# Latent attention with rotary embedding plus shared and routed expert feed-forward

A Trainium2 kernel in raw Bass, and a series of changes to it. Each change is traced through the code, then its result is given.

The kernel normalises the input, computes router weights and adds the shared and routed expert outputs to `acc`, into which the attention output is added as well. Attention runs over 64 groups: the tensor queue computes scores, transposes, value products and output projections in PSUM, the vector queue takes row maxima and turns part of the probabilities, and the scalar queue applies `Exp` and evacuates PSUM. The sync and scalar queues start the DMAs that stack rotated queries and keys into `qk` and exchange transposed blocks into `fastT`, while the Pool engine rotates pieces and adds scaled heads to `acc`. Products trail the slow transposes by `LAG = 4` groups and the projection by one more, and rings such as `slowT`, `oT` and `scaled` hold two or more groups at once. Each engine's instruction stream is written out by hand, and counting semaphores order the engines against one another.

## The inputs

The reference program's inputs, by name, type and shape:

~~~text
L0_attn_x: float32 [2, 1024, 128]
L0_attn_wq: float32 [1024, 128]
L0_attn_w_kv_down: float32 [64, 128]
L0_attn_w_k_up: float32 [1024, 64]
L0_attn_w_v_up: float32 [1024, 64]
L0_attn_wo: float32 [128, 1024]
L0_ffn_gate_weight: float32 [16, 128]
L0_ffn_expert_up: float32 [16, 128, 64]
L0_ffn_expert_down: float32 [16, 64, 128]
L0_ffn_shared_up: float32 [128, 256]
L0_ffn_shared_down: float32 [256, 128]
~~~

## The kernel

This version passes the check below.

~~~python
from contextlib import ExitStack
import numpy as np
import concourse.bass as bass
from concourse import mybir
f32 = mybir.dt.float32
f32r = mybir.dt.float32r
bf16 = mybir.dt.bfloat16
ALU = mybir.AluOpType
ACT = mybir.ActivationFunctionType
AX = mybir.AxisListType
P = 128
B, S, D = 2, 1024, 128
HEADS, HD, LAT = 16, 64, 64
TILES = B * S // P
QB = S // P
QUADS = HEADS // 4
UNITS = B * QUADS
HALF = HD // 2
E, EI, SI = 16, 64, 256
CH = (E * EI + SI) // P
ECH = E * EI // P
GROUPS, TOPG, TOPK = 4, 2, 4
SCALING = 2.5
EPS = 1e-5
TB = 512
LONG, SHORT = [7, 6, 5, 4], [0, 1, 2, 3]
RING = 8
LAG = 4
SLOTS = LAG + 1
PAIRS = 2
GRPS = 4 * PAIRS * UNITS
FAST = 5
SLOW = 4
def unit_of(k):
    return k // 8
def pair_of(k):
    return k % 8 // 4
def blocks_of(k, r):
    return (LONG if r < 2 else SHORT)[k % 4] + 1
def ring_col(k, r):
    return k % RING * 4 + r
QW = S // 4
PIECES = 8
EARLY = [6, 5]
LATER = sum(EARLY)
def early_pieces(w, k):
    return [sum(EARLY[:w]) + k] if k < EARLY[w] else []
def pieces_at(k):
    return [k + LATER] if 0 <= k < PIECES * UNITS - LATER else []
def quarter(e):
    return slice(e % 4 * QW, e % 4 * QW + QW)
def rope_bank(e):
    return 6 + e % 2 if e < LATER else 7
PAD = E // 2
BLOCKS = B * S // TB
PASSES, PASS_CH, DOWN_LAG = B * S // (2 * TB), 2 * ECH, 2
STACK = 16 * 4
SWAPS = 16 * 16
def block_kernel(nc, x, wq, w_down, w_kup, w_vup, wo, gate, e_up, e_down, s_up, s_down,
                 c_rope, c_ident, c_mask, c_sel, c_lower, out):
    ctx = ExitStack()
    with ctx:
        def sb(name, shape, dt, into=ctx):
            return into.enter_context(nc.sbuf_tensor(name, shape, dt))
        def sem(name):
            return ctx.enter_context(nc.semaphore(name))
        acc = sb("acc", [P, TILES, P], f32)
        rope = sb("rope", [P, 2, S], f32)
        xT = sb("xT", [P, B * S], f32)
        lT = sb("lT", [P, B * S], f32r)
        wqT = sb("wqT", [P, 2 * QUADS, P], f32)
        wkT = sb("wkT", [P, 2 * QUADS, 2, P], f32r)
        lat = sb("lat", [P, TILES, LAT], f32)
        mix = sb("mix", [P, HEADS // 2, P], f32)
        ident = sb("ident", [P, P], f32)
        identb = sb("identb", [P, P], bf16)
        mask = sb("mask", [P, S], bf16)
        prod = sb("prod", [P, 2, 2, 2, QW], f32)
        negmax = sb("negmax", [P, 4 * RING], f32)
        den = sb("den", [P, 4 * RING], f32)
        rden = sb("rden", [P, 4 * RING], f32)
        roped0 = sb("roped0", [P, 2, 2, S], f32)
        qk = [sb(f"qk{p}", [P, 2, S], f32) for p in range(PAIRS)]
        first = ExitStack()
        with first:
            xn = sb("xn", [P, TILES, P], f32, first)
            wq_raw = sb("wq_raw", [P, 2 * QUADS, D], f32, first)
            wo_raw = sb("wo_raw", [P, HEADS // 2, P], f32, first)
        roped = [roped0, sb("roped1", [P, 2, 2, S], f32)]
        early = ExitStack()
        with early:
            hid_shared = sb("hid_shared", [P, 2, CH - ECH, TB], f32, early)
            shared_out = sb("shared_out", [P, TILES, P], f32, early)
            top8 = sb("top8", [P, TILES, 8], f32, early)
            prefix = sb("prefix", [P, 2, TILES, PAD + E], f32, early)
            wk_raw = sb("wk_raw", [P, 2 * QUADS, 2, LAT], f32, early)
            wv_raw = sb("wv_raw", [P, HEADS // 2, LAT], f32, early)
            woT = sb("woT", [P, HEADS // 2, P], f32, early)
            comb3 = sb("comb3", [P, TILES, P], bf16, early)
            sel_raw = sb("sel_raw", [P, ECH * P], f32, early)
            lower = sb("lower", [P, E, E], f32, early)
            mask_raw = sb("mask_raw", [P, P], f32, early)
            gate_raw = sb("gate_raw", [E, D], f32, early)
            tokenT = sb("tokenT", [P, LAT + E], f32, early)
            wd_raw = sb("wd_raw", [P, D], f32, early)
            wdT = sb("wdT", [P, P], f32, early)
            stats = sb("stats", [P, TILES, 6], f32, early)
            mv = sb("mv", [P, TILES, 2], f32, early)
            std = sb("std", [P, 4, TILES], f32, early)
            route = sb("route", [P, 8, TILES * E], f32, early)
            hid = sb("hid", [P, ECH, TB], f32, early)
            up = sb("up", [P, CH * P], f32, early)
            down = sb("down", [P, CH, P], f32, early)
            sel = sb("sel", [P, ECH, P], bf16, early)
            cT = sb("cT", [P, B * S], bf16, early)
        prob_l = [[sb(f"prob_l{s}{a}", [P, S], f32) for a in range(2)] for s in range(2)]
        prob_s = [[sb(f"prob_s{s}{a}", [P, TB], f32) for a in range(2)] for s in range(2)]
        zig = [sb(f"zig{s}", [P, 4, 2, 2, FAST, 32], f32) for s in range(2)]
        fastT = [sb(f"fastT{s}", [P, 4, 2, 2, FAST, 32], f32) for s in range(2)]
        slowT = [sb(f"slowT{s}", [P, 2, SLOW, P], f32) for s in range(SLOTS)]
        oT = [sb(f"oT{s}", [P, 2 * P], f32) for s in range(2)]
        scaled = [sb(f"scaled{s}", [P, 2, 2, P], f32) for s in range(2)]
        ps = ctx.enter_context(nc.psum_tensor("ps", [P, 8, TB], f32))
        def long_ps(a):
            return ps[:, 2 * a:2 * a + 2, :].rearrange("p a n -> p (a n)")
        def row_ps(k, r):
            width = blocks_of(k, r) * P
            return long_ps(r)[:, 0:width] if r < 2 else ps[:, r - 2, 0:width]
        def row_sb(k, r):
            return (prob_l if r < 2 else prob_s)[k % 2][r % 2][:, 0:blocks_of(k, r) * P]
        def slow_blocks(k):
            return [(0, kb) for kb in range(FAST, blocks_of(k, 0))] + [(2, kb) for kb in range(blocks_of(k, 2))]
        def halves(bank, t):
            return ps[:, bank, :].rearrange("p (g h t j) -> p t g h j", g=2, h=4, t=2)[:, t]
        def quad_rows(weights, t):
            return weights.rearrange("p (g t) (h j) -> p t g h j", t=2, h=4)[:, t]
        in_ident, in_consts, in_small, in_wq, in_wk, in_wv, in_rope, in_exp = map(
            sem, "in_ident in_consts in_small in_wq in_wk in_wv in_rope in_exp".split())
        in_x = [sem("in_x0"), sem("in_x1")]
        zeroed, ln_var, ln_std, ln_done, dve_own = map(sem, "zeroed ln_var ln_std ln_done dve_own".split())
        wk_twice, consts_cast, first_pe, first_act, first_dve = map(
            sem, "wk_twice consts_cast first_pe first_act first_dve".split())
        comb_done, combT_pe, combT_done = map(sem, "comb_done combT_pe combT_done".split())
        up_pe, silu_act, gated, down_pe, added, shared_up, shared_act, shared_down, shared_out_done = map(
            sem, "up_pe silu_act gated down_pe added shared_up shared_act shared_down shared_out_done".split())
        long_done, short_done, max_done, exp_done, rden_done = map(
            sem, "long_done short_done max_done exp_done rden_done".split())
        slow_pe, slow_act, zig_done, pv_done, o_done, proj_pe, scaled_done, ad_done = map(
            sem, "slow_pe slow_act zig_done pv_done o_done proj_pe scaled_done ad_done".split())
        rope_pe, rope_dve, rot_done, stored = map(sem, "rope_pe rope_dve rot_done stored".split())
        in_fast = [sem("in_fast0"), sem("in_fast1")]
        in_qk = [sem("in_qk0"), sem("in_qk1")]
        block = ctx.enter_context(nc.Block())
        @block.sync
        def _(sp):
            x_tiles = x.rearrange("b (i p) d -> p (b i) d", p=P)
            for half in range(2):
                tiles = slice(QB * half, QB * half + QB)
                sp.dma_start(acc[:, tiles, :], x_tiles[:, tiles, :]).then_inc(in_x[half], 16)
            sp.dma_start(wk_raw[:, :, 0, :], w_kup.rearrange("(c p) l -> p c l", p=P)).then_inc(in_wk, 16)
            sp.dma_start(lower[:], c_lower).then_inc(in_consts, 16)
            sp.dma_start(mask_raw[:], c_mask).then_inc(in_consts, 16)
            sp.dma_start(sel_raw[:], c_sel).then_inc(in_consts, 16)
            sp.dma_start(down[:, 0:ECH, :], e_down.rearrange("(c f) i h -> (f i) c h", f=2)).then_inc(in_exp, 16)
            sp.dma_start(down[:, ECH:, :], s_down.rearrange("(c p) h -> p c h", p=P)).then_inc(in_exp, 16)
            sp.dma_start(up[:, E * EI:], s_up).then_inc(in_exp, 16)
            sp.dma_start(up[:, 0:E * EI].rearrange("p (e i) -> p e i", i=EI),
                         e_up.rearrange("e h i -> h e i")).then_inc(in_exp, 16)
            sp.dma_start(rope[:], c_rope).then_inc(in_rope, 16)
            def stack(n, p):
                for a in range(2):
                    for t in range(2):
                        head, at = 2 * p + a, HD * a + HALF * t
                        sp.dma_start(qk[p][at:at + HALF, :, :],
                                     roped[n % 2][HALF * head:HALF * head + HALF, :, t, :]).then_inc(in_qk[p], 16)
            def exchange(j):
                s = j % 2
                sp.wait_ge(zig_done, 4 * j + 4)
                if j >= 2:
                    sp.wait_ge(pv_done, 2 * (j - 1))
                for turn_ in range(4):
                    for qi in range(4):
                        ki = (qi + turn_) % 4
                        sp.dma_start(fastT[s][32 * ki:32 * ki + 32, qi],
                                     zig[s][32 * qi:32 * qi + 32, ki]).then_inc(in_fast[s], 16)
            sp.wait_ge(rot_done, PIECES)
            for p in range(PAIRS):
                stack(0, p)
            out_tiles = out.rearrange("b (i p) d -> p (b i) d", p=P)
            for k in range(-1, GRPS):
                if k >= 0 and k % 2:
                    exchange(k // 2)
                if k == GRPS // 2 + LAG + 3:
                    sp.wait_ge(ad_done, GRPS)
                    sp.dma_start(out_tiles[:, 0:QB, :], acc[:, 0:QB, :]).then_inc(stored, 16)
            sp.wait_ge(ad_done, 2 * GRPS)
            sp.dma_start(out_tiles[:, QB:, :], acc[:, QB:, :]).then_inc(stored, 16)
            for p in range(PAIRS):
                sp.wait_ge(in_qk[p], STACK * UNITS)
            sp.wait_ge(stored, 32)
        @block.tensor
        def _(pe):
            def done(ins):
                ins.then_inc(first_pe, 1)
            pe.wait_ge(in_ident, 16)
            pe.wait_ge(in_small, 16 * 3)
            nc.tensor.transpose(ps[:, 0, 0:P], wd_raw[:], ident[:])
            done(nc.tensor.transpose(ps[:, 0, P:P + E], gate_raw[:], ident[0:E, 0:E]))
            pe.wait_ge(in_wq, 16)
            for half in range(2):
                for c in range(4):
                    last = nc.tensor.transpose(ps[:, 1 + half, c * P:(c + 1) * P], wq_raw[:, 4 * half + c, :], ident[:])
                done(last)
            pe.wait_ge(wk_twice, 1)
            for half in range(2):
                for c in range(4):
                    last = nc.tensor.transpose(ps[:, 3 + half, c * P:(c + 1) * P],
                                               wk_raw[:, 4 * half + c, :, :].rearrange("p a l -> p (a l)"), ident[:])
                done(last)
            for b, bank in enumerate((7, 0, 1, 2)):
                pe.wait_ge(ln_done, 4 * (b + 1))
                if b:
                    pe.wait_ge(first_act, b)
                for c in range(4):
                    last = nc.tensor.transpose(ps[:, bank, c * P:(c + 1) * P], xn[:, 4 * b + c, :], ident[:])
                done(last)
            pe.wait_ge(first_act, 9)
            pe.wait_ge(first_dve, 2)
            for i in range(TILES):
                last = nc.tensor.matmul(ps[:, 3 + i // 4, i % 4 * (LAT + E):(i % 4 + 1) * (LAT + E)],
                                        xT[:, i * P:(i + 1) * P], tokenT[:], start=True, stop=True)
            done(last)
            for c, bank in enumerate((7, 0, 1, 2)):
                done(nc.tensor.matmul(ps[:, bank, :], wdT[:], xT[:, c * TB:(c + 1) * TB], start=True, stop=True))
            pe.wait_ge(first_act, 11)
            pe.wait_ge(in_wv, 16 * 2)
            for half in range(2):
                for c in range(4):
                    last = nc.tensor.transpose(ps[:, 5 + half, c * P:(c + 1) * P], wo_raw[:, 4 * half + c, :], ident[:])
                done(last)
            for half in range(2):
                pe.wait_ge(first_act, 16 + half)
                for c in range(4):
                    for a in range(2):
                        rows = slice(HD * a, HD * a + HD)
                        last = nc.tensor.matmul(ps[rows, 3 + half, c * P:(c + 1) * P], wv_raw[rows, 4 * half + c, :],
                                                woT[rows, 4 * half + c, :], start=True, stop=True)
                done(last)
            def rotary(e):
                n, z = e // PIECES, e % PIECES
                tokens = bass.ds(n // QUADS * S + z % 4 * QW, QW)
                for t in range(2):
                    to = ps[:, rope_bank(e), t * QW:(t + 1) * QW]
                    w = 2 * (n % QUADS) + t
                    if z < 4:
                        last = nc.tensor.matmul(to, wqT[:, w, :], xT[:, tokens], start=True, stop=True)
                    else:
                        nc.tensor.matmul(to, wkT[:, w, 0, :], lT[:, tokens], start=True, stop=False)
                        last = nc.tensor.matmul(to, wkT[:, w, 1, :], lT[:, tokens], start=False, stop=True)
                last.then_inc(rope_pe, 1)
            pe.wait_ge(in_exp, 64)
            for b in range(BLOCKS + 1):
                for c in range(CH - ECH):
                    if b == BLOCKS:
                        break
                    if b == 0:
                        pe.wait_ge(first_act, 17)
                    else:
                        pe.wait_ge(shared_act, 2 * b + c - 1)
                    nc.tensor.matmul(ps[:, 5 + c, :], up[:, (ECH + c) * P:(ECH + c + 1) * P],
                                     xT[:, b * TB:(b + 1) * TB], start=True, stop=True).then_inc(shared_up, 1)
                if b == 0:
                    continue
                pe.wait_ge(shared_act, 2 * b)
                if b == BLOCKS:
                    pe.wait_ge(consts_cast, 3)
                    pe.wait_ge(comb_done, 1)
                    for i in range(TILES):
                        bank = ps[:, 5 + i // 8, :].bitcast(bf16)
                        last = nc.tensor.transpose(bank[:, i % 8 * P:(i % 8 + 1) * P], comb3[:, i, :], identb[:])
                    last.then_inc(combT_pe, 1)
                if b <= 2:
                    pe.wait_ge(first_act, 17 + b)
                else:
                    pe.wait_ge(shared_out_done, b - 2)
                for i in range(TB // P):
                    for c in range(CH - ECH):
                        last = nc.tensor.matmul(ps[:, 3 + (b - 1) % 2, i * P:(i + 1) * P],
                                                hid_shared[:, (b - 1) % 2, c, i * P:(i + 1) * P],
                                                down[:, ECH + c, :], start=(c == 0), stop=(c == CH - ECH - 1))
                last.then_inc(shared_down, 1)
            pe.wait_ge(first_dve, 6)
            pe.wait_ge(combT_done, 1)
            pe.wait_ge(shared_out_done, BLOCKS)
            def scores(k, r, chunk):
                p, width = pair_of(k), blocks_of(k, r) * P
                rows = slice(width - P, width)
                lo, hi = chunk * TB, min(chunk * TB + TB, width)
                ended = hi == width
                for a in range(2):
                    half = slice(HD * a, HD * a + HD)
                    to = long_ps(a)[:, lo:hi] if r == 0 else ps[:, a, lo:hi]
                    mm = nc.tensor.matmul(to, qk[p][half, 0, rows], qk[p][half, 1, lo:hi], start=True, stop=True)
                    if ended:
                        mm.then_inc(long_done if r == 0 else short_done, 1)
            def long_scores(k):
                if k:
                    pe.wait_ge(max_done, 4 * k)
                if k % 4 == 0:
                    pe.wait_ge(in_qk[pair_of(k)], STACK * (unit_of(k) + 1))
                for chunk in range(2):
                    scores(k, 0, chunk)
            def short_scores(k):
                pe.wait_ge(max_done, 4 * k + 2)
                scores(k, 2, 0)
            def turn_slow(k):
                pe.wait_ge(exp_done, 4 * k + 4)
                if k:
                    pe.wait_ge(slow_act, 2 * k)
                else:
                    pe.wait_ge(added, 2 * BLOCKS)
                for a in range(2):
                    for n, (r, kb) in enumerate(slow_blocks(k)):
                        last = nc.tensor.transpose(ps[:, 4 + a, n * P:(n + 1) * P],
                                                   row_sb(k, r + a)[:, kb * P:(kb + 1) * P], ident[:])
                    last.then_inc(slow_pe, 1)
            def products(k):
                s, first = k // 2 % 2, QB * (unit_of(k) // QUADS)
                pe.wait_ge(slow_act, 2 * k + 2)
                pe.wait_ge(in_fast[s], SWAPS * (k // 4 + 1))
                if k:
                    pe.wait_ge(scaled_done, 4 * k)
                turned = [(0, kb, None) for kb in range(FAST)] + [(r, kb, n) for n, (r, kb) in enumerate(slow_blocks(k))]
                for at, (r, kb, n) in enumerate(turned):
                    for a in range(2):
                        to = ps[HD * a:HD * a + HD, 6, (r // 2) * P:(r // 2 + 1) * P]
                        probs = fastT[s][:, :, k % 2, a, kb, :] if n is None else slowT[k % SLOTS][:, a, n, :]
                        last = nc.tensor.matmul(to, lat[:, first + kb, :], probs, start=(at == 0),
                                                stop=(at == len(turned) - 1))
                last.then_inc(pv_done, 1)
            def project(k):
                m0 = unit_of(k) % QUADS * 2 + pair_of(k)
                pe.wait_ge(o_done, k + 1)
                pe.wait_ge(rope_dve, min(k + LAG + 1 + LATER, PIECES * UNITS))
                for c in range(2):
                    for a in range(2):
                        half = slice(HD * a, HD * a + HD)
                        last = nc.tensor.matmul(ps[:, 7 - a, c * P:(c + 1) * P],
                                                oT[k % 2][half, c * P:(c + 1) * P], mix[half, m0, :],
                                                start=True, stop=True)
                        if c == 1:
                            last.then_inc(proj_pe, 1)
            for w in range(PASSES):
                for k in range(PASS_CH + DOWN_LAG):
                    if k < PASS_CH:
                        c = k % ECH
                        cols = bass.ds(w * (2 * TB) + k // ECH * TB, TB)
                        if k >= 2:
                            pe.wait_ge(gated, w * PASS_CH + k - 1)
                        elif w:
                            pe.wait_ge(gated, w * PASS_CH)
                        nc.tensor.matmul(ps[:, k % 2, :], up[:, c * P:(c + 1) * P], xT[:, cols],
                                         start=True, stop=True)
                        nc.tensor.matmul(ps[:, 2 + k % 2, :], sel[:, c, :], cT[:, cols],
                                         start=True, stop=True).then_inc(up_pe, 1)
                    if w == PASSES - 1 and k == PASS_CH:
                        pe.wait_ge(gated, PASSES * PASS_CH)
                        long_scores(0)
                    for e in early_pieces(w, k):
                        if e >= 2:
                            pe.wait_ge(rope_dve, e - 1)
                        rotary(e)
                    d = k - DOWN_LAG
                    if d >= 0:
                        c = d % ECH
                        pe.wait_ge(gated, w * PASS_CH + d + 1)
                        if d == 0:
                            pe.wait_ge(added, w * 2 + BLOCKS)
                        for i in range(TB // P):
                            last = nc.tensor.matmul(ps[:, 4 + d // ECH, i * P:(i + 1) * P],
                                                    hid[:, c, i * P:(i + 1) * P], down[:, c, :],
                                                    start=(c == 0 and i == 0), stop=(c == ECH - 1 and i == TB // P - 1))
                        last.then_inc(down_pe, 1)
            for k in range(-1, GRPS + LAG + 1):
                if 0 <= k and k + 1 < GRPS:
                    long_scores(k + 1)
                if k >= LAG + 1:
                    project(k - LAG - 1)
                if 0 <= k < GRPS:
                    turn_slow(k)
                for e in pieces_at(k):
                    if k >= LAG + 1:
                        pe.wait_ge(scaled_done, 4 * (k - LAG - 1) + 2)
                    pe.wait_ge(rope_dve, e)
                    rotary(e)
                if k + 1 < GRPS:
                    short_scores(k + 1)
                if LAG <= k < GRPS + LAG:
                    products(k - LAG)
        @block.scalar
        def _(act):
            def copy(dst, src, scale=1.0):
                return nc.scalar.activation(dst, src, ACT.Copy, scale=scale)
            def copied(ins):
                ins.then_inc(first_act, 1)
            def bank4(bank):
                return ps[:, bank, :].rearrange("p (c n) -> p c n", c=4)
            act.dma_start(ident[:], c_ident).then_inc(in_ident, 16)
            for half in range(2):
                act.dma_start(wd_raw[LAT * half:LAT * half + LAT, :], w_down).then_inc(in_small, 16)
            act.dma_start(gate_raw[:], gate).then_inc(in_small, 16)
            act.dma_start(wq_raw[:], wq.rearrange("(c p) d -> p c d", p=P)).then_inc(in_wq, 16)
            act.dma_start(wo_raw[:].rearrange("p c r -> p (c r)"), wo).then_inc(in_wv, 16)
            act.dma_start(wv_raw[:], w_vup.rearrange("(c p) l -> p c l", p=P)).then_inc(in_wv, 16)
            act.wait_ge(ln_var, 1)
            nc.scalar.activation(std[:, 1, :], std[:, 0, :], ACT.Sqrt).then_inc(ln_std, 1)
            act.wait_ge(first_pe, 1)
            copy(wdT[:], ps[:, 0, 0:P])
            copy(tokenT[:, 0:LAT], ps[:, 0, 0:LAT])
            copied(copy(tokenT[:, LAT:], ps[:, 0, P:P + E]))
            for half in range(2):
                act.wait_ge(first_pe, 2 + half)
                for t in range(2):
                    last = copy(quad_rows(wqT[:, 4 * half:4 * half + 4, :], t), halves(1 + half, t), HD ** -0.5)
                copied(last)
            for half in range(2):
                act.wait_ge(first_pe, 4 + half)
                for t in range(2):
                    last = copy(quad_rows(wkT[:, 4 * half:4 * half + 4, 0, :], t), halves(3 + half, t))
                copied(last)
            for b, bank in enumerate((7, 0, 1, 2)):
                act.wait_ge(first_pe, 6 + b)
                copied(copy(xT[:, b * TB:(b + 1) * TB], ps[:, bank, :]))
            by_token = ps[:, 3:7, 0:4 * (LAT + E)].rearrange("p b (i n) -> p b i n", i=4)
            act.wait_ge(first_pe, 10)
            copied(nc.scalar.activation(route[:, 0, :].rearrange("p (b i e) -> p b i e", b=4, i=4),
                                        by_token[:, :, :, LAT:], ACT.Exp, scale=-1.0))
            copied(copy(lat[:].rearrange("p (b i) l -> p b i l", i=4), by_token[:, :, :, 0:LAT]))
            for c, bank in enumerate((7, 0, 1, 2)):
                act.wait_ge(first_pe, 11 + c)
                copied(copy(lT[:, c * TB:(c + 1) * TB], ps[:, bank, :]))
            for half in range(2):
                act.wait_ge(first_pe, 15 + half)
                copied(copy(woT[:, 4 * half:4 * half + 4, :], bank4(5 + half)))
            for half in range(2):
                act.wait_ge(first_pe, 17 + half)
                copied(copy(mix[:, 4 * half:4 * half + 4, :], bank4(3 + half)))
            for b in range(BLOCKS + 1):
                for c in range(CH - ECH):
                    if b == BLOCKS:
                        break
                    act.wait_ge(shared_up, 2 * b + c + 1)
                    if b >= 2:
                        act.wait_ge(shared_down, b - 1)
                    nc.scalar.activation(hid_shared[:, b % 2, c, :], ps[:, 5 + c, :], ACT.Silu).then_inc(shared_act, 1)
                if b == BLOCKS:
                    act.wait_ge(combT_pe, 1)
                    for half in range(2):
                        last = copy(cT[:, half * S:(half + 1) * S], ps[:, 5 + half, :].bitcast(bf16))
                    last.then_inc(combT_done, 1)
                if b:
                    act.wait_ge(shared_down, b)
                    copy(shared_out[:, 4 * b - 4:4 * b, :], bank4(3 + (b - 1) % 2)).then_inc(shared_out_done, 1)
            for w in range(PASSES):
                for k in range(PASS_CH):
                    act.wait_ge(up_pe, w * PASS_CH + k + 1)
                    if w * PASS_CH + k >= ECH:
                        act.wait_ge(down_pe, w * PASS_CH + k - ECH + 1)
                    nc.scalar.activation(hid[:, k % ECH, :], ps[:, k % 2, :], ACT.Silu).then_inc(silu_act, 1)
            def stack(n, p):
                for a in range(2):
                    for t in range(2):
                        head, at = 2 * p + a, HD * a + HALF * t
                        act.dma_start(qk[p][at:at + HALF, :, :],
                                      roped[n % 2][HALF * head:HALF * head + HALF, :, t, :]).then_inc(in_qk[p], 16)
            def copy_output(k):
                act.wait_ge(pv_done, k + 1)
                if k >= 2:
                    act.wait_ge(proj_pe, 2 * (k - 1))
                copy(oT[k % 2][:], ps[:, 6, 0:2 * P]).then_inc(o_done, 1)
            def scale_rows(k):
                act.wait_ge(rden_done, k + 1)
                if k >= 2:
                    act.wait_ge(ad_done, 2 * (k - 1))
                for a in range(2):
                    act.wait_ge(proj_pe, 2 * k + a + 1)
                    for c in range(2):
                        col = ring_col(k, 2 * c + a)
                        copy(scaled[k % 2][:, a, 1 - c, :], ps[:, 7 - a, c * P:(c + 1) * P],
                             rden[:, col:col + 1]).then_inc(scaled_done, 1)
            def softmax_exp(k, r):
                col = ring_col(k, r)
                act.wait_ge(max_done, 4 * k + r + 1)
                row = row_sb(k, r)
                nc.scalar.activation(row, row, ACT.Exp, bias=negmax[:, col:col + 1], scale=-1.0,
                                     accum_out=den[:, col:col + 1]).then_inc(exp_done, 1)
            def copy_slow(k, a):
                act.wait_ge(slow_pe, 2 * k + a + 1)
                if k >= SLOTS:
                    act.wait_ge(pv_done, k - SLOTS + 1)
                copy(slowT[k % SLOTS][:, a], ps[:, 4 + a, :].rearrange("p (c n) -> p c n", c=SLOW)).then_inc(slow_act, 1)
            for k in range(-1, GRPS + LAG + 1):
                n = unit_of(k + 2)
                if (k + 2) % 8 == 0 and 1 <= n < UNITS:
                    act.wait_ge(rot_done, PIECES * (n + 1))
                    stack(n, 0)
                n = unit_of(k)
                if 0 < k < GRPS and k % 8 == 0:
                    act.wait_ge(short_done, 2 * 8 * n)
                    stack(n, 1)
                if k >= LAG + 1:
                    scale_rows(k - LAG - 1)
                if k + 1 < GRPS:
                    softmax_exp(k + 1, 0)
                    softmax_exp(k + 1, 1)
                if 0 <= k < GRPS:
                    copy_slow(k, 0)
                    copy_slow(k, 1)
                if LAG <= k < GRPS + LAG:
                    copy_output(k - LAG)
                if k + 1 < GRPS:
                    softmax_exp(k + 1, 2)
                    softmax_exp(k + 1, 3)
        @block.vector
        def _(dve):
            own = [0]
            def then(ins):
                own[0] += 1
                ins.then_inc(dve_own, 1)
                dve.wait_ge(dve_own, own[0])
            for i in range(TILES):
                if i % QB == 0:
                    dve.wait_ge(in_x[i // QB], 16)
                last = nc.vector.bn_stats(stats[:, i, :], acc[:, i, :])
            then(last)
            for i in range(TILES):
                last = nc.vector.bn_aggr(mv[:, i, :], stats[:, i, :])
            then(last)
            nc.vector.tensor_scalar(std[:, 0, :], mv[:, :, 1], EPS, None, ALU.add).then_inc(ln_var, 1)
            dve.wait_ge(ln_std, 1)
            then(nc.vector.reciprocal(std[:, 2, :], std[:, 1, :]))
            then(nc.vector.tensor_tensor(std[:, 3, :], std[:, 0, :], std[:, 2, :], ALU.mult))
            then(nc.vector.tensor_tensor(std[:, 2, :], std[:, 1, :], std[:, 3, :], ALU.add))
            then(nc.vector.tensor_scalar(std[:, 3, :], std[:, 2, :], 0.5, None, ALU.mult))
            then(nc.vector.reciprocal(std[:, 0, :], std[:, 3, :]))
            for i in range(TILES):
                nc.vector.tensor_scalar(xn[:, i, :], acc[:, i, :], mv[:, i, 0:1], std[:, 0, i:i + 1],
                                        ALU.subtract, ALU.mult).then_inc(ln_done, 1)
            for half in range(2):
                dve.wait_ge(first_act, 4 + half)
                for t in range(2):
                    hi = quad_rows(wkT[:, 4 * half:4 * half + 4, 0, :].bitcast(f32), t)
                    last = nc.vector.tensor_tensor(quad_rows(wkT[:, 4 * half:4 * half + 4, 1, :], t),
                                                   halves(3 + half, t), hi, ALU.subtract)
                last.then_inc(first_dve, 1)
            def turn(e):
                if e >= 2:
                    dve.wait_ge(rot_done, e - 1)
                dve.wait_ge(rope_pe, e + 1)
                halves_ = ps[:, rope_bank(e), :].rearrange("p (t n) -> p t n", t=2)
                nc.vector.tensor_tensor(prod[:, e % 2], halves_.unsqueeze(2).broadcast_to([P, 2, 2, QW]),
                                        rope[:, :, quarter(e)].unsqueeze(1).broadcast_to([P, 2, 2, QW]),
                                        ALU.mult).then_inc(rope_dve, 1)
            dve.wait_ge(first_act, 10)
            G = TILES * GROUPS
            r_ = [route[:, n, :] for n in range(8)]
            then(nc.vector.tensor_scalar(r_[1], r_[0], 1.0, None, ALU.add))
            then(nc.vector.reciprocal(r_[2], r_[1]))
            four = r_[2].rearrange("p (g a b) -> p g a b", a=2, b=2)
            big, small = r_[3][:, 0:2 * G], r_[3][:, 2 * G:4 * G]
            nc.vector.tensor_tensor(big.rearrange("p (g a) -> p g a", a=2), four[:, :, :, 0], four[:, :, :, 1], ALU.max)
            then(nc.vector.tensor_tensor(small.rearrange("p (g a) -> p g a", a=2), four[:, :, :, 0], four[:, :, :, 1],
                                         ALU.min))
            b2, s2 = big.rearrange("p (g a) -> p g a", a=2), small.rearrange("p (g a) -> p g a", a=2)
            first, a1, a2, second = (r_[4][:, n * G:(n + 1) * G] for n in range(4))
            nc.vector.tensor_tensor(first, b2[:, :, 0], b2[:, :, 1], ALU.max)
            nc.vector.tensor_tensor(a1, b2[:, :, 0], b2[:, :, 1], ALU.min)
            then(nc.vector.tensor_tensor(a2, s2[:, :, 0], s2[:, :, 1], ALU.max))
            then(nc.vector.tensor_tensor(second, a1, a2, ALU.max))
            gsum, grank, gmask = (r_[5][:, n * G:(n + 1) * G] for n in range(3))
            then(nc.vector.tensor_tensor(gsum, first, second, ALU.add))
            def ranks(vals, n, over, ties, low_n, result):
                v = vals.rearrange("p (t e) -> p t e", e=n)
                other = v.unsqueeze(2).broadcast_to([P, TILES, n, n])
                this = v.unsqueeze(3).broadcast_to([P, TILES, n, n])
                nc.vector.tensor_tensor(over, other, this, ALU.is_gt)
                then(nc.vector.tensor_tensor(ties, other, this, ALU.is_equal))
                then(nc.vector.tensor_tensor(ties, ties, low_n.unsqueeze(1).broadcast_to([P, TILES, n, n]), ALU.mult))
                then(nc.vector.tensor_tensor(over, over, ties, ALU.add))
                then(nc.vector.tensor_reduce(result.rearrange("p (t e) -> p t e", e=n), over, AX.X, ALU.add))
            lower4 = lower[:, 0:GROUPS, 0:GROUPS]
            cmp4 = [r_[n].rearrange("p (t a b) -> p t a b", a=GROUPS, b=GROUPS) for n in (6, 7)]
            dve.wait_ge(in_consts, 16 * 3)
            ranks(gsum, GROUPS, cmp4[0], cmp4[1], lower4, grank)
            then(nc.vector.tensor_scalar(gmask, grank, float(TOPG), None, ALU.is_lt))
            masked = r_[1]
            then(nc.vector.tensor_tensor(masked.rearrange("p (g e) -> p g e", e=E // GROUPS),
                                         r_[2].rearrange("p (g e) -> p g e", e=E // GROUPS),
                                         gmask.unsqueeze(2).broadcast_to([P, G, E // GROUPS]), ALU.mult))
            by_tile = [r_[n].rearrange("p (t e) -> p t e", e=E) for n in range(8)]
            for i in range(TILES):
                last = nc.vector.max(top8[:, i, :], by_tile[1][:, i, :])
            then(last)
            fourth = top8[:, :, TOPK - 1:TOPK].broadcast_to([P, TILES, E])
            dve.wait_ge(zeroed, 1)
            nc.vector.tensor_tensor(by_tile[3], by_tile[1], fourth, ALU.is_gt)
            then(nc.vector.tensor_tensor(prefix[:, 0, :, PAD:], by_tile[1], fourth, ALU.is_equal))
            nc.vector.tensor_reduce(r_[7][:, 0:TILES], by_tile[3], AX.X, ALU.add)
            nc.vector.tensor_copy(by_tile[5], prefix[:, 0, :, PAD:])
            shift, at = 1, 0
            while shift < E:
                then(nc.vector.tensor_tensor(prefix[:, 1 - at, :, PAD:], prefix[:, at, :, PAD:],
                                             prefix[:, at, :, PAD - shift:PAD + E - shift], ALU.add))
                shift, at = 2 * shift, 1 - at
            then(nc.vector.tensor_tensor(by_tile[4], prefix[:, at, :, PAD:],
                                         r_[7][:, 0:TILES].unsqueeze(2).broadcast_to([P, TILES, E]), ALU.add))
            then(nc.vector.tensor_scalar(r_[6], r_[4], float(TOPK), None, ALU.is_le))
            then(nc.vector.tensor_tensor(r_[5], r_[5], r_[6], ALU.mult))
            then(nc.vector.tensor_tensor(r_[4], r_[5], r_[3], ALU.add))
            then(nc.vector.tensor_tensor(r_[5], r_[2], r_[4], ALU.mult))
            chosen = r_[5].rearrange("p (t e) -> p t e", e=E)
            then(nc.vector.tensor_reduce(r_[6][:, 0:TILES], chosen, AX.X, ALU.add))
            then(nc.vector.tensor_scalar(r_[6][:, TILES:2 * TILES], r_[6][:, 0:TILES], 1e-20, None, ALU.add))
            then(nc.vector.reciprocal(r_[6][:, 0:TILES], r_[6][:, TILES:2 * TILES]))
            then(nc.vector.tensor_tensor(r_[7].rearrange("p (t e) -> p t e", e=E), chosen,
                                         r_[6][:, 0:TILES].unsqueeze(2).broadcast_to([P, TILES, E]), ALU.mult))
            then(nc.vector.tensor_scalar(r_[0], r_[7], SCALING, None, ALU.mult))
            rest = r_[0]
            for part in range(3):
                to = comb3[:, :, 32 * part:32 * part + E]
                left = rest.rearrange("p (t e) -> p t e", e=E)
                if part == 2:
                    nc.vector.tensor_copy(to, left).then_inc(comb_done, 1)
                else:
                    then(nc.vector.tensor_copy(to, left))
                    nxt = r_[1 + part]
                    then(nc.vector.tensor_tensor(nxt.rearrange("p (t e) -> p t e", e=E), left, to, ALU.subtract))
                    rest = nxt
            def add_down(w, block_):
                dve.wait_ge(added, BLOCKS)
                dve.wait_ge(down_pe, w * PASS_CH + (block_ + 1) * ECH)
                rows = acc[:, bass.ds(w * (2 * TB // P) + block_ * (TB // P), TB // P), :]
                nc.vector.tensor_tensor(rows, rows, ps[:, 4 + block_, :].rearrange("p (c n) -> p c n", c=4),
                                        ALU.add).then_inc(added, 1)
            for c, bank in enumerate((7, 0, 1, 2)):
                dve.wait_ge(first_act, 12 + c)
                rows, cols = slice(LAT, 2 * LAT), slice(c * TB, (c + 1) * TB)
                nc.vector.tensor_tensor(lT[rows, cols], ps[rows, bank, :], lT[rows, cols].bitcast(f32),
                                        ALU.subtract).then_inc(first_dve, 1)
            dve.wait_ge(in_rope, 16)
            def row_max(k, r):
                col, width = ring_col(k, r), blocks_of(k, r) * P
                if r < 2:
                    dve.wait_ge(long_done, 2 * k + r + 1)
                else:
                    dve.wait_ge(short_done, 2 * k + r - 1)
                if k >= 2:
                    dve.wait_ge(slow_pe, 2 * (k - 1))
                nc.vector.tensor_tensor_reduce(row_sb(k, r), row_ps(k, r), mask[:, S - width:], -1.0, 3e38,
                                               ALU.add, ALU.min,
                                               accum_out=negmax[:, col:col + 1]).then_inc(max_done, 1)
            def reciprocals(k):
                cols = slice(ring_col(k, 0), ring_col(k, 0) + 4)
                dve.wait_ge(exp_done, 4 * k + 4)
                nc.vector.reciprocal(rden[:, cols], den[:, cols]).then_inc(rden_done, 1)
            def turn_fast(k, a):
                dve.wait_ge(exp_done, 4 * k + a + 1)
                if k >= 4:
                    dve.wait_ge(in_fast[k // 2 % 2], SWAPS * (k // 4))
                nc.vector.transpose(zig[k // 2 % 2][:, :, k % 2, a].rearrange("p c b n -> p b c n"),
                                    row_sb(k, a)[:, 0:FAST * P].rearrange("p (b c n) -> p b c n", b=FAST, c=4))\
                    .then_inc(zig_done, 1)
            for w in range(PASSES):
                for k in range(PASS_CH):
                    dve.wait_ge(silu_act, w * PASS_CH + k + 1)
                    nc.vector.tensor_tensor(hid[:, k % ECH, :], hid[:, k % ECH, :], ps[:, 2 + k % 2, :],
                                            ALU.mult).then_inc(gated, 1)
                    for e in early_pieces(w, k):
                        turn(e)
                    if k == ECH + DOWN_LAG:
                        add_down(w, 0)
                if w == PASSES - 1:
                    row_max(0, 0)
                    row_max(0, 1)
                add_down(w, 1)
            for k in range(-1, GRPS):
                if 0 <= k and k + 1 < GRPS:
                    row_max(k + 1, 0)
                    row_max(k + 1, 1)
                if k >= 0:
                    turn_fast(k, 0)
                    turn_fast(k, 1)
                if k + 1 < GRPS:
                    row_max(k + 1, 2)
                    row_max(k + 1, 3)
                if k >= 0:
                    reciprocals(k)
                for e in pieces_at(k):
                    turn(e)
        @block.gpsimd
        def _(pool):
            pool.wait_ge(in_wk, 16)
            nc.gpsimd.tensor_copy(wk_raw[:, :, 1, :], wk_raw[:, :, 0, :]).then_inc(wk_twice, 1)
            nc.gpsimd.memset(comb3[:], 0.0)
            nc.gpsimd.memset(prefix[:, :, :, 0:PAD], 0.0).then_inc(zeroed, 1)
            pool.wait_ge(in_ident, 16)
            nc.gpsimd.tensor_copy(identb[:], ident[:]).then_inc(consts_cast, 1)
            pool.wait_ge(in_consts, 16 * 3)
            nc.gpsimd.memset(mask[:, 0:S - P], 0.0)
            nc.gpsimd.tensor_copy(mask[:, S - P:], mask_raw[:]).then_inc(consts_cast, 1)
            nc.gpsimd.tensor_copy(sel[:].rearrange("p c n -> p (c n)"), sel_raw[:]).then_inc(consts_cast, 1)
            for b in range(BLOCKS):
                pool.wait_ge(shared_out_done, b + 1)
                rows = acc[:, 4 * b:4 * b + 4, :]
                nc.gpsimd.tensor_tensor(rows, rows, shared_out[:, 4 * b:4 * b + 4, :], ALU.add).then_inc(added, 1)
            def rotate(e):
                n, z = e // PIECES, e % PIECES
                pool.wait_ge(rope_dve, e + 1)
                if n >= 2 and z == 0:
                    for p in range(PAIRS):
                        pool.wait_ge(in_qk[p], STACK * (n - 1))
                x1, x2 = prod[:, e % 2, 0], prod[:, e % 2, 1]
                to = roped[n % 2][:, z // 4, :, quarter(e)]
                nc.gpsimd.tensor_tensor(to[:, 0, :], x1[:, 0, :], x2[:, 1, :], ALU.subtract)
                nc.gpsimd.tensor_tensor(to[:, 1, :], x2[:, 0, :], x1[:, 1, :], ALU.add).then_inc(rot_done, 1)
            def add_head(k, a):
                lower_i, gap = SHORT[k % 4], LONG[k % 4] - SHORT[k % 4]
                rows = acc[:, bass.ds(unit_of(k) // QUADS * QB + lower_i, 2, step=gap), :]
                if 2 * k + a:
                    pool.wait_ge(ad_done, 2 * k + a)
                pool.wait_ge(scaled_done, 4 * k + 2 * a + 2)
                nc.gpsimd.tensor_tensor(rows, rows, scaled[k % 2][:, a], ALU.add).then_inc(ad_done, 1)
            for e in range(LATER):
                rotate(e)
            pool.wait_ge(added, 2 * BLOCKS)
            for k in range(-1, GRPS + LAG + 1):
                if k >= LAG + 1:
                    add_head(k - LAG - 1, 0)
                    add_head(k - LAG - 1, 1)
                for e in pieces_at(k):
                    rotate(e)
def kernel(L0_attn_x, L0_attn_wq, L0_attn_w_kv_down, L0_attn_w_k_up, L0_attn_w_v_up, L0_attn_wo,
           L0_ffn_gate_weight, L0_ffn_expert_up, L0_ffn_expert_down, L0_ffn_shared_up, L0_ffn_shared_down):
    import concourse.bacc as bacc
    from concourse.bass_utils import run_bass_kernel_spmd
    inv_freq = (np.float32(1.0) / np.float32(10000.0) ** (np.arange(0, HD, 2, dtype=np.float32) / np.float32(HD)))
    angle = (np.arange(S, dtype=np.float32)[None, :] * inv_freq[:, None]).astype(np.float32)
    rope = np.stack([np.cos(angle), np.sin(angle)], 1).astype(np.float32)
    rope = np.ascontiguousarray(np.tile(rope, (4, 1, 1)))
    sel = np.zeros((P, ECH, P), np.float32)
    for part in range(3):
        for e in range(E):
            sel[32 * part + e, e // 2, EI * (e % 2):EI * (e % 2) + EI] = 1.0
    lower = np.ascontiguousarray(np.broadcast_to(np.tril(np.ones((E, E), np.float32), -1), (P, E, E)))
    arrays = {
        "x": L0_attn_x, "wq": L0_attn_wq, "w_down": L0_attn_w_kv_down, "w_kup": L0_attn_w_k_up,
        "w_vup": L0_attn_w_v_up, "wo": L0_attn_wo, "gate": L0_ffn_gate_weight, "e_up": L0_ffn_expert_up,
        "e_down": L0_ffn_expert_down, "s_up": L0_ffn_shared_up, "s_down": L0_ffn_shared_down,
        "c_rope": rope, "c_ident": np.eye(P, dtype=np.float32),
        "c_mask": np.triu(np.full((P, P), -1e30, np.float32), 1),
        "c_sel": sel.reshape(P, ECH * P), "c_lower": lower,
    }
    nc = bacc.Bacc("TRN2", target_bir_lowering=False, num_devices=1)
    args = []
    for name in list(arrays):
        a = np.ascontiguousarray(arrays[name])
        arrays[name] = a
        args.append(nc.dram_tensor(name, a.shape, mybir.dt.from_np(a.dtype), kind="ExternalInput").ap())
    args.append(nc.dram_tensor("out", (B, S, D), f32, kind="ExternalOutput").ap())
    block_kernel(nc, *args)
    r = run_bass_kernel_spmd(nc, [arrays], core_ids=[0])
    return r.results[0]["out"]
~~~

## The check

Each version is built for the chip and then run in the instruction-level simulator with its race detector on. The run must end, and the outputs must be finite and agree with the reference within bounds. A version can fail by a data race (a PSUM bank conflict among them), a semaphore race, a deadlock, NaN or inf, wrong values, a read of memory that it has not written, or a refusal by the build. The simulator fills memory that was never written with NaN and refuses most reads of bytes that still belong to an earlier tile.

## Change 1, to the kernel above

~~~diff
--- before.py
+++ after.py
@@ -505,7 +505,7 @@
                     act.wait_ge(rot_done, PIECES * (n + 1))
                     stack(n, 0)
                 n = unit_of(k)
-                if 0 < k < GRPS and k % 8 == 0:
+                if k > 0 and k % 8 == 0:
                     act.wait_ge(short_done, 2 * 8 * n)
                     stack(n, 1)
                 if k >= LAG + 1:
@@ -516,11 +516,11 @@
                 if 0 <= k < GRPS:
                     copy_slow(k, 0)
                     copy_slow(k, 1)
-                if LAG <= k < GRPS + LAG:
-                    copy_output(k - LAG)
                 if k + 1 < GRPS:
                     softmax_exp(k + 1, 2)
                     softmax_exp(k + 1, 3)
+                if LAG <= k < GRPS + LAG:
+                    copy_output(k - LAG)
         @block.vector
         def _(dve):
             own = [0]
~~~

The change drops the upper bound `k < GRPS` from the guard of `stack(n, 1)` on the scalar queue and moves `copy_output(k - LAG)` behind `softmax_exp(k + 1, 2)` and `softmax_exp(k + 1, 3)`. Two things are to be checked: whether any `stack` call admitted at `k = GRPS` leaves `qk[1]`, `roped` and `in_qk[1]` consistent through kernel end, and whether both `softmax_exp` calls can complete without the `o_done` increment now queued behind them.

The scalar loop is `for k in range(-1, GRPS + LAG + 1)`, so `k` runs to 68, and `k = 64` passes `if k > 0 and k % 8 == 0:` with `n = 8`. The wait on `short_done` asks for 128, which 64 groups at two increments each supply, so the scores have read `qk[1]`. The queue had waited for `rot_done` at 64 in iteration 54, so `roped[0]` is complete. The count differs: eight units bring `in_qk[1]` to 512, and `stack(8, 1)` adds four increments of 16, up to 576. `long_scores(60)` and `sp.wait_ge(in_qk[p], STACK * UNITS)` both ask for 512.

Both moved-ahead `softmax_exp` calls need `short_scores(k + 1)`. On the tensor queue it precedes `products(k - LAG)` and follows `project(k - LAG - 1)`, whose `o_done` comes from the previous scalar iteration. The second place holds.

No engine waits for `in_qk[1]` beyond 512, so the program may end with four transfers and their increments unordered. Nothing reads `qk[1]` afterwards, so `out` keeps its values on a chip; the rule on the program's end is broken.

Verdict: it fails with a semaphore race.

Result: the version failed with a semaphore race.

~~~text
SemaphoreRace: The program ends on core 0 but no engine of the core is ordered after these semaphore increments. Wait for each on core 0 before the program ends (a plain Pool drain also waits for Pool's own DMAs):
  semaphore $152 in_qk1: Activation (I-6059) (incremented it to 528), Activation (I-6060) (incremented it to 544), Activation (I-6061) (incremented it to 560), Activation (I-6062) (incremented it to 576)
~~~

## Change 2, to the kernel above

~~~diff
--- before.py
+++ after.py
@@ -195,8 +195,6 @@
                     sp.dma_start(out_tiles[:, 0:QB, :], acc[:, 0:QB, :]).then_inc(stored, 16)
             sp.wait_ge(ad_done, 2 * GRPS)
             sp.dma_start(out_tiles[:, QB:, :], acc[:, QB:, :]).then_inc(stored, 16)
-            for p in range(PAIRS):
-                sp.wait_ge(in_qk[p], STACK * UNITS)
             sp.wait_ge(stored, 32)
         @block.tensor
         def _(pe):
@@ -516,11 +514,11 @@
                 if 0 <= k < GRPS:
                     copy_slow(k, 0)
                     copy_slow(k, 1)
-                if LAG <= k < GRPS + LAG:
-                    copy_output(k - LAG)
                 if k + 1 < GRPS:
                     softmax_exp(k + 1, 2)
                     softmax_exp(k + 1, 3)
+                if LAG <= k < GRPS + LAG:
+                    copy_output(k - LAG)
         @block.vector
         def _(dve):
             own = [0]
~~~

The change removes the sync queue's final waits on `in_qk` and moves `copy_output(k - LAG)` behind `softmax_exp(k + 1, 2)` and `softmax_exp(k + 1, 3)` on the scalar queue. Two things are to be checked: whether every `stack` transfer into `qk` is still waited for before the kernel ends, and whether both `softmax_exp` calls can complete without the `o_done` increment now queued behind them.

Each `stack(n, p)` starts four transfers of 16 on `in_qk[p]`. The sync queue calls it for unit 0 and the scalar queue for units 1 to 7, so each semaphore ends at 8 * 64 = 512. `pe.wait_ge(in_qk[pair_of(k)], STACK * (unit_of(k) + 1))` asks for 512 on `in_qk[0]` at `k = 56` and for 512 on `in_qk[1]` at `k = 60`. The Trainium skill (DMA: Bandwidth & Descriptors) says that the full count means all data landed, and 512 is the total of all 32 transfers. The tensor engine is therefore ordered after every one.

`softmax_exp(k + 1, 2)` and `softmax_exp(k + 1, 3)` wait for `row_max`, which waits for `short_scores(k + 1)`. The tensor queue issues that before `products(k - LAG)`. Ahead of it stands `project(k - LAG - 1)`, whose `o_done` was given in the previous scalar iteration.

The later copy still finds its data: `products(k - LAG + 1)` waits for `scaled_done` of group `k - LAG`, which needs `project(k - LAG)` and so this copy's `o_done`.

Verdict: it passes the check.

Result: the version passed the check.

## Change 3, on top of change 2

~~~diff
--- before.py
+++ after.py
@@ -503,7 +503,7 @@
                     act.wait_ge(rot_done, PIECES * (n + 1))
                     stack(n, 0)
                 n = unit_of(k)
-                if 0 < k < GRPS and k % 8 == 0:
+                if k > 0 and k % 8 == 0:
                     act.wait_ge(short_done, 2 * 8 * n)
                     stack(n, 1)
                 if k >= LAG + 1:
~~~

The change drops the upper bound `k < GRPS` from the guard of `stack(n, 1)` on the scalar queue, in a version without the sync queue's final `in_qk` waits. Two things are to be checked: whether any `stack` transfer admitted at `k = GRPS` is ordered after the last reads of `qk[1]` and writes of `roped[0]`, and whether the kernel may end correctly with no later wait on `in_qk[1]`.

At `k = 64` the scalar queue passes `if k > 0 and k % 8 == 0:`, and `unit_of(64)` is 8. `act.wait_ge(short_done, 2 * 8 * n)` asks for 128, reached by the second increment of `short_scores(63)`, so every matmul that reads `qk[1]` has finished. The source is `roped[8 % 2]`, that is `roped[0]`, last written for unit 6. The queue waited for `rot_done` at `PIECES * 8 = 64` in iteration 54, after which no piece is rotated. The transfer's reads and writes are ordered.

Units 0 to 7 add 64 each to `in_qk[1]`, 512 in all. `stack(8, 1)` starts four more transfers of 16 and carries the count to 576. The largest wait on this semaphore is in `long_scores(60)`, `STACK * (unit_of(k) + 1)` = 512. The Pool waits in `rotate` ask for at most `STACK * 6` = 384, and the sync queue ends on `ad_done` and `stored`.

No engine is ordered after the four extra increments when the program ends, a semaphore race. `qk[1]` is never read again, so on a chip the values in `out` would stand.

Verdict: it fails with a semaphore race.

Result: the version failed with a semaphore race.

~~~text
SemaphoreRace: The program ends on core 0 but no engine of the core is ordered after these semaphore increments. Wait for each on core 0 before the program ends (a plain Pool drain also waits for Pool's own DMAs):
  semaphore $152 in_qk1: Activation (I-6057) (incremented it to 528), Activation (I-6058) (incremented it to 544), Activation (I-6059) (incremented it to 560), Activation (I-6060) (incremented it to 576)
~~~
